# A change to a kernel

A Trainium2 kernel in raw Bass for eight cores. Each change is traced through the code before it is run; then its result is given, and at the end why.

## The inputs

From the reference program:

~~~python
kernel_name = 'mk_seq_preln_d1_jaxref_1024_aaff14'
def setup_inputs(seed: int = 0):
    np.random.seed(seed)
    _w = jnp.asarray
    def _L0_attn_setup():
        import jax, jax.numpy as jnp
        import numpy as np
        def _zoh_discretize(log_A, B_param, log_dt):
            dt = jnp.exp(log_dt)
            A = -jnp.exp(log_A)
            Abar = jnp.exp(A * dt)
            eps = 1e-06
            small = jnp.abs(A) < eps
            denom = jnp.where(small, jnp.ones_like(A), A)
            frac = (Abar - 1.0) / denom
            frac = jnp.where(small, dt, frac)
            Bbar = frac * B_param
            return (Abar, Bbar)
        key = jax.random.key(seed)
        ks = jax.random.split(key, 7)
        B, L, D, N = (4, 4096, 1024, 64)
        x = jax.random.normal(ks[0], (B, L, D), dtype=jnp.float32)
        W_in = jax.random.normal(ks[1], (N, D), dtype=jnp.float32) * (1.0 / np.sqrt(D))
        W_out = jax.random.normal(ks[2], (D, N), dtype=jnp.float32) * (1.0 / np.sqrt(N))
        log_A = jax.random.normal(ks[3], (N,), dtype=jnp.float32) * 0.02
        B_param = jax.random.normal(ks[4], (N,), dtype=jnp.float32) * 0.02
        C_param = jax.random.normal(ks[5], (N,), dtype=jnp.float32) * 0.02
        log_dt = jnp.float32(np.log(1.0))
        return {'x': x, 'W_in': W_in, 'W_out': W_out, 'log_A': log_A, 'B_param': B_param, 'C_param': C_param, 'log_dt': log_dt}
    _L0_attn_in = _L0_attn_setup()
    def _L0_ffn_setup():
        import jax, jax.numpy as jnp
        import numpy as np
        EMBED_DIM = 1024
        HIDDEN = 4 * EMBED_DIM
        BATCH, SEQ = (4, 4096)
        EPS = 1e-05
        def _quant_weight(w):
            s = jnp.clip(jnp.mean(jnp.abs(w)), EPS, None)
            wq = jnp.clip(jnp.round(w / s), -1.0, 1.0) * s
            return w + jax.lax.stop_gradient(wq - w)
        def _quant_act(x):
            scale = 127.0 / jnp.clip(jnp.max(jnp.abs(x), axis=-1, keepdims=True), EPS, None)
            xq = jnp.clip(jnp.round(x * scale), -128.0, 127.0) / scale
            return x + jax.lax.stop_gradient(xq - x)
        def _bitlinear(x, w):
            return jnp.einsum('bsi,oi->bso', _quant_act(x), _quant_weight(w))
        key = jax.random.key(seed)
        k1, k2, k3 = jax.random.split(key, 3)
        x = jax.random.normal(k1, (BATCH, SEQ, EMBED_DIM), dtype=jnp.float32)
        w1 = jax.random.normal(k2, (HIDDEN, EMBED_DIM), dtype=jnp.float32) * (1.0 / np.sqrt(EMBED_DIM))
        w2 = jax.random.normal(k3, (EMBED_DIM, HIDDEN), dtype=jnp.float32) * (1.0 / np.sqrt(HIDDEN))
        return {'x': x, 'w1': w1, 'w2': w2}
    _L0_ffn_in = _L0_ffn_setup()
    _d = {
        "L0_attn_x": _L0_attn_in["x"],
        "L0_attn_W_in": _L0_attn_in["W_in"],
        "L0_attn_W_out": _L0_attn_in["W_out"],
        "L0_attn_log_A": _L0_attn_in["log_A"],
        "L0_attn_B_param": _L0_attn_in["B_param"],
        "L0_attn_C_param": _L0_attn_in["C_param"],
        "L0_attn_log_dt": _L0_attn_in["log_dt"],
        "L0_ffn_w1": _L0_ffn_in["w1"],
        "L0_ffn_w2": _L0_ffn_in["w2"],
    }
    _x0 = _d["L0_attn_x"]
    _d["L0_attn_x"] = jax.random.normal(jax.random.fold_in(jax.random.key(seed), 1), (4, 8192, 1024), dtype=_x0.dtype)
    del _x0
    return _d
~~~

## The kernel

This version passes the check below. Parts that the changes do not touch are left out, as marked.

~~~python
import numpy as np
from contextlib import ExitStack
import concourse.bass as bass
import concourse.mybir as mybir
from concourse.bass_utils import run_bass_kernel_spmd
F32 = mybir.dt.float32
F16 = mybir.dt.float16
BF16 = mybir.dt.bfloat16
FP8 = mybir.dt.float8e4
AF = mybir.ActivationFunctionType
ALU = mybir.AluOpType
AX = mybir.AxisListType
B, L, D, N, H = 4, 8192, 1024, 64, 4096
NCORE = 8
FIRST, LATER = 33, 31
OWN = {False: FIRST, True: LATER}
RING = 17
NWT = 8
KB = 1024
EPS = 1e-5
MAGIC = 1536.0
TU = 2.0 ** -9
VE_TILES = {1: (0, 4, 5), 2: (0, 4)}
ORDER2 = (0, 1, 4, 2, 3, 5, 6, 7)
PAIR0 = 9
NX = 7
def build_nc():
    nc = bass.Bass("TRN2", target_bir_lowering=False)
    dr = {}
    for n, shp in [("xh", (FIRST, 128, D)), ("xo", (LATER, 128, D)),
# ... lines 31 to 33 left out
        dr[n] = nc.dram_tensor(n, list(shp), F32, kind="ExternalInput").ap()
    role_d = nc.dram_tensor("role", [1, 1], mybir.dt.int32, kind="ExternalInput").ap()
    out_d = nc.dram_tensor("out", [FIRST, 128, D], F32, kind="ExternalOutput").ap()
    def sb(name, cols, dt=F32, parts=128):
        return nc.alloc_sbuf_tensor(name, [parts, cols], dt).ap()
    BIG = sb("BIG", 200 * 256)
    VIEW = {dt: BIG.bitcast(dt) for dt in (F16, BF16, FP8)}
    VIEW[F32] = BIG
    SIZE = {F32: 4, F16: 2, BF16: 2, FP8: 1}
    def at(kb, cols, dt=F32, parts=128):
        o = kb * KB // SIZE[dt]
        return VIEW[dt][0:parts, o:o + cols]
# ... lines 46 to 48 left out
    t2g = [at(196, 4096, FP8)] + [at(4 * i, 4096, FP8) for i in range(7)]
    t2T = [t.rearrange("p (m d) -> p m d", m=4) for t in t2g]
    junk = t2g[0]
    ahead = at(144, 4096)
# ... lines 53 to 83 left out
    tb = [[a.rearrange("p (k n) -> p k n", k=4) for a in r] for r in tb_f]
    def k2T_of(c):
        return k2Te[c] if c < 2 else k2T[c % 2]
    def x_of(c):
        return xs[c % NX]
    def a2_of(c, n=1):
        return a2[:, (c + 3) % 4:(c + 3) % 4 + n]
    def two(t, c, n=1):
        return t[:, (c + 1) % 2:(c + 1) % 2 + n]
    def mv_of(c):
        return mvo[c] if c < 2 else mv[c % 2]
    def ve_of(c):
        return veo[c] if c < 2 else ve[c % 2]
    def inv_of(c):
        return invo[c] if c < 2 else inv[c % 2]
    def xb_of(c):
        return xbe[c] if c < 2 else x_of(c)
    def xn_of(c):
        return xne[c] if c < 2 else xns[c % 2]
    def xnT_of(c):
        return (xnTe[c] if c < 2 else xnTs[c % 2]).rearrange("p (k t) -> p k t", k=8)
    def h_of(c):
        return h[0] if c == 0 else h[(c + 1) % 2]
# ... lines 107 to 116 left out
    sm = sb("sm", 142)
    def s1(i, n=1):
        return sm[:, i:i + n]
    st = s1(0, 12).rearrange("p (a s) -> p a s", a=2)
    mv = [s1(12 + 2 * i, 2) for i in range(4)]
    ve = [s1(20 + i) for i in range(4)]
    inv = [s1(24 + i) for i in range(4)]
    nb1 = [s1(28 + i) for i in range(2)]
    mv2, ve2, inv2 = s1(30, 2), s1(32), s1(33)
    amx, cl, rr, q1 = [s1(34 + i) for i in range(4)]
    am4, sc2, am2, cl2, r2 = s1(99, 8), s1(42, 2), s1(108, 2), s1(110, 2), s1(112, 2)
    magic, nmagic = s1(107), s1(114)
    a1 = [s1(46 + i) for i in range(4)]
    a2 = s1(50, 4)
    cw, nhalf, s1o, s2o, wsum, sbuf_s = [s1(54 + i) for i in range(6)]
    dtc, mcol, g0, g1, h0 = [s1(60 + i) for i in range(5)]
    wab = s1(116, 18)
    mvo, veo, invo = [s1(134 + 2 * i, 2) for i in range(2)], [s1(138 + i) for i in range(2)], [s1(140 + i) for i in range(2)]
    st3 = s1(74, 12).rearrange("p (a s) -> p a s", a=2)
    wab2 = s1(86, 8)
    tu, rs = s1(95), s1(96)
    CN = ["expA", "Aneg", "lnab", "Abar", "am1", "mask", "d1", "den", "rden",
          "f0", "f1", "f3", "Bbar", "CB"]
    cblk = sb("cblk", len(CN), F32, 64)
    col = {n: cblk[:, i:i + 1] for i, n in enumerate(CN)}
    pw = nc.alloc_psum_tensor("pw", [128, 2048], F32).ap()
    pr = nc.alloc_psum_tensor("pr", [128, 512], F32).ap()
    pout, pout2 = pw[:, 0:1024], pw[:, 1024:2048]
    pm1 = [pw[:, 1024:1536], pw[:, 1536:2048], pr]
    pp = [pw[:, 0:512], pw[:, 1024:1536]]
    pq = [pw[:, 512:1024], pw[:, 1536:2048]]
    py = nc.alloc_psum_tensor("py", [128, 1024], F32).ap()
    pu = nc.alloc_psum_tensor("pu", [128, 512], F32).ap()
    ptot = pu[:, 256:257]
    pmean = pu[0:64, 264:265]
    SEMS = (["par", "winl", "wtl", "wol", "gp", "ea", "lnab", "abar", "zoh", "winT",
             "pve", "pinv", "pP", "pG", "h0", "tot1", "tot2", "thr1", "thr2",
             "abs1", "abs2", "pab", "sg1", "sg2", "q1", "q2", "ms", "u", "scan", "hb", "y", "x2",
             "ve1", "rstd", "inv1", "xn", "ve2", "inv2", "k1", "mm1", "gelu", "k2h", "k2", "mm2", "out"]
            + [f"xr{i}" for i in range(RING)] + [f"w{i}" for i in range(NWT)]
            + ["xe0", "xe1"] + [f"xl{i}" for i in range(2, NX)] + [f"xm{i}" for i in range(NX)] + [f"od{i}" for i in range(NX)]
            + [f"{n}{i}" for n in ("xT", "kT", "hT") for i in range(2)]
            + ["wp", "id", "pxn", "exn", "pk1", "ek1", "hs", "tsum", "t3", "ssum"]
            + [f"M{i}" for i in range(1, 8)] + ["sn1", "sn2", "sn3", "a11", "a12", "a22"]
            + ["g11", "g12", "g21", "g22"])
    with ExitStack() as ctx:
        S = {n: ctx.enter_context(nc.semaphore(n)) for n in SEMS}
        block = ctx.enter_context(nc.Block())
        def wait_xT(eng, c):
            if c < 2:
                eng.wait_ge(S["exn"], c + 1)
            else:
                eng.wait_ge(S[f"xT{c % 2}"], 16 * (c // 2))
        def wait_kT(eng, c):
            if c < 2:
                eng.wait_ge(S["ek1"], c + 1)
            else:
                eng.wait_ge(S[f"kT{c % 2}"], 16 * (c // 2))
        def wait_xb(eng, c, later):
            if c < 2:
                eng.wait_ge(S[f"xe{c}"], 32 if later else 16)
            else:
                eng.wait_ge(S[f"xl{c}" if c < NX else f"xm{c % NX}"], 16 * max(1, c // NX))
        def first_half(c):
            return xpl[c] if c < 2 else xr[c % RING]
        def wait_xh(eng, c):
            if c < 2:
                eng.wait_ge(S[f"xe{c}"], 16)
            else:
                eng.wait_ge(S[f"xr{c % RING}"], 16 * (c // RING + (1 if c % RING >= 2 else 0)))
        def hT_count(c):
            return 16 * (c // 2 + 1 + c % 2)
        def pairs(own):
            return (own - PAIR0) // 2
        def load_w1(sp, i, p):
            sp.dma_start(out=wtile[i][:, p * 1024:(p + 1) * 1024],
                         in_=dr["w1t"][i, p]).then_inc(S[f"w{i}"], 16)
        def sync_program(sp, later):
            own = OWN[later]
            if later:
                part = 8
                for c in range(2, FIRST):
# ... lines 199 to 201 left out
                    if c == 7:
                        sp.dma_start(out=win_f, in_=dr["win"][:, :]).then_inc(S["winl"], 16)
                    if c >= RING and c % 2:
                        load_w1(sp, part // 4, part % 4)
                        part += 1
# ... lines 207 to 209 left out
                for p in range(part, 4 * NWT):
                    if p == 24:
                        sp.wait_ge(S["pG"], RING + 4)
                    elif p == 28:
                        sp.wait_ge(S["pG"], RING + 8)
                    load_w1(sp, p // 4, p % 4)
# ... lines 216 to 226 left out
            def txn(c):
                sp.wait_ge(S["xn"], c + 1)
                if c >= 2:
                    sp.wait_ge(S["u"], c - 1)
                sp.dma_start_transpose(out=xnT_of(c), in_=xn_of(c)).then_inc(S[f"xT{c % 2}"], 16)
            def tk1(c):
                sp.wait_ge(S["k1"], c + 1)
                if c == 2:
                    sp.wait_ge(S["hT1"], 32)
                if c < PAIR0 + 2:
                    sp.wait_ge(S["mm1"], 8 * (c - 1))
                else:
                    sp.wait_ge(S["M4"], 4 * ((c - PAIR0) // 2))
                sp.dma_start_transpose(out=k1Th[c % 2], in_=k1s[c % 2]).then_inc(S[f"kT{c % 2}"], 16)
            def tk2(c):
                sp.wait_ge(S["k2"], c + 1)
                if c == 0:
                    sp.wait_ge(S["k2h"], 2)
                elif c == 1:
                    sp.wait_ge(S["hT0"], 16)
                    for i in range(2):
# ... lines 248 to 250 left out
                else:
                    sp.wait_ge(S["mm2"], c - 1)
                sp.dma_start_transpose(out=k2T_of(c), in_=k2b[c % 2]).then_inc(S[f"hT{c % 2}"], 16)
            def load(c):
                if c < NX:
                    sp.wait_ge(S["q2"], {2: 2, 3: 5, 4: 5, 5: 7, 6: 7}[c])
                    sp.dma_start(out=x_of(c), in_=dr["xo" if later else "xh"][c]).then_inc(S[f"xl{c}"], 16)
                elif c < own:
                    sp.wait_ge(S[f"od{c % NX}"], 16 * (c // NX))
                    sp.dma_start(out=x_of(c), in_=dr["xo" if later else "xh"][c]).then_inc(S[f"xm{c % NX}"], 16)
            tk2(0)
            tk2(1)
# ... lines 263 to 307 left out
        def _(sp):
            sp.dma_start(out=pcol, in_=dr["pcol"][:, :]).then_inc(S["par"], 16)
            sp.dma_start(out=prow, in_=dr["prow"][:, :]).then_inc(S["par"], 16)
            for c in range(2):
                sp.dma_start(out=xpl[c], in_=dr["xh"][c]).then_inc(S[f"xe{c}"], 16)
            sp.dma_start(out=winT_f, in_=dr["winT"][:, :]).then_inc(S["wtl"], 16)
            sp.dma_start(out=wout_f, in_=dr["woutT"][:, :]).then_inc(S["wol"], 16)
            for p in range(8):
                load_w1(sp, p // 4, p % 4)
            role = sp.value_load(role_d[0:1, 0:1])
            with sp.If(role == 1):
                sync_program(sp, True)
            with sp.Else():
                sync_program(sp, False)
        def gpsimd_program(g, later):
            own = OWN[later]
            if later:
                for c in range(FIRST):
                    g.wait_ge(S["pve"], c + 1)
                    if c >= 4:
                        g.wait_ge(S["pP"], c - 3)
                    g.tensor_tensor(inv[c % 4], ve[c % 4], nhalf, ALU.pow).then_inc(S["pinv"], 1)
            def inv1(c):
                g.wait_ge(S["ve1"], c + 1)
                if c >= 2:
                    g.wait_ge(S["xn"], c - 1)
                g.tensor_tensor(inv_of(c), ve_of(c), nhalf, ALU.pow).then_inc(S["rstd"], 1)
                g.wait_ge(S["rstd"], c + 1)
                g.tensor_scalar(nb1[c % 2], mv_of(c)[:, 0:1], inv_of(c), -1.0, op0=ALU.mult,
                                op1=ALU.mult).then_inc(S["inv1"], 1)
            def inv2_(c):
                g.wait_ge(S["ve2"], c + 1)
                if c >= 1:
                    g.wait_ge(S["k1"], c)
                g.tensor_tensor(inv2, ve2, nhalf, ALU.pow).then_inc(S["inv2"], 1)
            def store(c):
                g.wait_ge(S["out"], c + 1)
                g.dma_start(out=out_d[c], in_=x_of(c)).then_inc(S[f"od{c % NX}"], 16)
            inv1(0)
            inv1(1)
            inv2_(0)
            inv2_(1)
            inv1(2)
            inv1(3)
            inv2_(2)
            inv1(4)
            inv2_(3)
            store(0)
            inv1(5)
            store(1)
            inv1(6)
            inv2_(4)
            inv2_(5)
            for b in range(4, 7):
                store(b - 2)
                inv1(b + 3)
                inv2_(b + 2)
            store(5)
            inv1(10)
            inv2_(9)
            inv1(11)
            inv2_(10)
            for q in range(pairs(own)):
                c0, c1 = PAIR0 + 2 * q, PAIR0 + 2 * q + 1
                store(c1 - 4)
                if c1 + 2 < own:
                    inv1(c1 + 2)
                if c0 + 4 < own:
                    inv1(c0 + 4)
                if c0 + 2 < own:
                    inv2_(c0 + 2)
                if c1 + 2 < own:
                    inv2_(c1 + 2)
                store(c0 - 2)
            for c in range(own - 3, own):
                store(c)
            for i in range(NX):
                g.wait_ge(S[f"od{i}"], 16 * len(range(i, own, NX)))
        @block.gpsimd
        def _(g):
            g.iota(pos, pattern=[[-128, FIRST]], base=FIRST * 128 - 1, channel_multiplier=-1,
                   allow_small_or_imprecise_dtypes=True)
            g.memset(ones, 1.0)
            g.memset(nhalf, -0.5)
            g.memset(tu, TU)
            g.memset(magic, MAGIC)
            g.memset(nmagic, -MAGIC)
            g.memset(wab, 0.0)
            g.iota(ident_f, pattern=[[-1, 128]], base=0, channel_multiplier=1,
                   allow_small_or_imprecise_dtypes=True)
            g.drain().then_inc(S["gp"], 1)
            role = g.value_load(role_d[0:1, 0:1])
            with g.If(role == 1):
                gpsimd_program(g, True)
            with g.Else():
                gpsimd_program(g, False)
        def scalar_program(s, later):
            own = OWN[later]
            s.wait_ge(S["par"], 32)
            s.activation(dtc, pcol[:, 3:4], AF.Exp, bias=0.0, scale=1.0)
            s.activation(col["expA"], pcol[0:64, 0:1], AF.Exp, bias=0.0, scale=1.0)
            if later:
                s.activation(expA_r, prow, AF.Exp, bias=0.0, scale=1.0)
            s.drain().then_inc(S["ea"], 1)
            s.wait_ge(S["lnab"], 1)
            s.wait_ge(S["gp"], 1)
            s.activation(col["Abar"], col["lnab"], AF.Exp, bias=0.0, scale=1.0)
            s.drain().then_inc(S["abar"], 1)
            def absum(src, col, sem):
                s.activation(junk[:, 0:src.shape[1]], src, AF.Abs, bias=0.0, scale=1.0,
                             accum_out=col, saturate=False)
                s.drain().then_inc(S[sem], 1)
            def absum1(w, part=4096):
                s.wait_ge(S[f"w{w}"], 64)
                i = 4 * w if w < 3 else 9 + w
                absum(wtile[w][:, 0:part], wab[:, i:i + 1], "abs1")
            def absum1q(i):
                s.wait_ge(S[f"w{i // 4}"], 64)
                absum(wtile[i // 4][:, i % 4 * 1024:(i % 4 + 1) * 1024], wab[:, i:i + 1], "abs1")
            def absum2(w):
                s.wait_ge(S[f"w{w}"], 80)
                absum(wtile[w], wab2[:, w:w + 1], "abs2")
            def absum2_ahead():
                s.wait_ge(S["wp"], 16)
                absum(ahead, wab2[:, 7:8], "abs2")
            if later:
                for c in range(FIRST):
                    s.activation(ech[c % 2], lnab_r, AF.Exp, bias=0.0, scale=pos[:, c:c + 1])
                    s.drain()
                    s.wait_ge(S["pinv"], c + 1)
                    if c >= 2:
                        s.wait_ge(S["pG"], c - 1)
                    s.activation(pch[c % 2], ech[c % 2], AF.Copy, bias=0.0,
                                 scale=inv[c % 4]).then_inc(S["pP"], 1)
                    if 4 <= c < 28 and c % 2 == 0:
                        absum1q((c - 4) // 2)
            def floor_clip(which, w):
                s.activation(wtile[w], wtile[w], AF.Relu, bias=tu, scale=cw)
                s.drain().then_inc(S[f"sg{which}"], 1)
            def gelu(c, gi):
                G = 8 * c + gi
                s.wait_ge(S["mm1"], G + 1)
                if gi == 0:
                    if c == 0:
                        s.wait_ge(S["k1"], 2)
                        s.wait_ge(S["ek1"], 2)
                    elif c == 2:
                        s.wait_ge(S["q2"], 6)
                    else:
                        s.wait_ge(S["k2h"], 1 if c == 1 else c - 1)
                        if c == 3:
                            s.wait_ge(S["hT1"], 32)
                s.activation(h_of(c)[:, gi * 512:(gi + 1) * 512], pm1[G % 3], AF.Gelu,
                             bias=0.0, scale=a1[c % 4]).then_inc(S["gelu"], 1)
            def xnorm(c):
                s.wait_ge(S["inv1"], c + 1)
                wait_xb(s, c, later)
                if c < 2:
                    if later:
                        s.wait_ge(S["pG"], 29)
                else:
                    s.wait_ge(S["q2"], 4)
                    if c >= 4:
                        s.wait_ge(S[f"xT{c % 2}"], 16 * (c // 2 - 1))
                s.activation(xn_of(c), xb_of(c), AF.Identity, bias=nb1[c % 2],
                             scale=inv_of(c)).then_inc(S["xn"], 1)
            def hbf(c):
                s.wait_ge(S["scan"], c + 1)
                if c >= 2:
                    s.wait_ge(S["y"], c - 1)
                s.copy(hb_s[c % 2], h_s[c % 2]).then_inc(S["hb"], 1)
            def k1evict(c):
                s.wait_ge(S["pk1"], c + 1)
                s.copy(k1T[c], (pout2 if c else pout).rearrange("p (k t) -> p k t", k=8)).then_inc(S["ek1"], 1)
            s.activation(s1(97), nhalf, AF.Gelu, bias=0.0, scale=1.0)
            if not later:
                absum1(0)
# ... lines 485 to 501 left out
                absum1(3)
                absum1(4)
                k1evict(0)
                absum1(5)
                absum1(6)
                k1evict(1)
            absum1(7, 2048)
            s.wait_ge(S["thr1"], 1)
            floor_clip(1, 1)
            floor_clip(1, 2)
            floor_clip(1, 3)
            gelu(0, 0)
            gelu(0, 1)
            absum2_ahead()
            floor_clip(1, 6)
            gelu(0, 2)
            gelu(0, 3)
            floor_clip(1, 7)
            for gi in range(4, 8):
                gelu(0, gi)
            absum2(0)
            for gi in range(3):
                gelu(1, gi)
            absum2(1)
            for gi in range(3, 6):
                gelu(1, gi)
            absum2(2)
            gelu(1, 6)
            gelu(1, 7)
            absum2(5)
            absum2(6)
            s.wait_ge(S["thr2"], 1)
            for w in (1, 2, 3, 5, 6):
                floor_clip(2, w)
            xnorm(2)
            floor_clip(2, 7)
            hbf(2)
            xnorm(3)
            def k2scaled(c):
                s.wait_ge(S["hs"], c - 2)
                s.wait_ge(S[f"hT{c % 2}"], hT_count(c - 2))
                s.activation(k2h[c % 2], h_of(c), AF.Identity, bias=magic,
                             scale=two(sc2, c)).then_inc(S["k2h"], 1)
            def k2int(c):
                s.wait_ge(S["k2h"], c + 1)
                s.activation(k2b[c % 2], k2h[c % 2], AF.Identity, bias=nmagic,
                             scale=1.0).then_inc(S["k2"], 1)
            def k2round(c):
                k2scaled(c)
                k2int(c)
            hbf(3)
            xnorm(4)
            for gi in range(6):
                gelu(2, gi)
            xnorm(5)
            gelu(2, 6)
            gelu(2, 7)
            for gi in range(3):
                gelu(3, gi)
            hbf(4)
            gelu(3, 3)
            gelu(3, 4)
            gelu(3, 5)
            hbf(5)
            gelu(3, 6)
            gelu(3, 7)
            xnorm(6)
            k2round(3)
# ... lines 570 to 594 left out
            def part(c, j, d):
                return h_of(c)[:, j * 1024 + d * 512:j * 1024 + (d + 1) * 512]
            def keep(g, src, dst, made, sem):
                s.wait_ge(S[made], g + 1)
                s.copy(dst, src).then_inc(S[sem], 1)
            def gelu_in(g, c, j, d, added, sem):
                s.wait_ge(S[added], g + 1)
                s.activation(part(c, j, d), part(c, j, d), AF.Gelu, bias=0.0,
                             scale=a1[c % 4]).then_inc(S[sem], 1)
            for q in range(pairs(own)):
                c0, c1 = PAIR0 + 2 * q, PAIR0 + 2 * q + 1
                def sn1(j):
                    keep(4 * q + j, pp[j % 2], part(c0, j, 0), "M1", "sn1")
                def sn2(j):
                    keep(4 * q + j, pp[j % 2], part(c0, j, 1), "M6", "sn2")
                def sn3(j):
                    keep(4 * q + j, pp[j % 2], part(c1, j, 1), "M7", "sn3")
                def g11(j):
                    gelu_in(4 * q + j, c0, j, 0, "a11", "g11")
                def g12(j):
                    gelu_in(4 * q + j, c0, j, 1, "a12", "g12")
                def g22(j):
                    gelu_in(4 * q + j, c1, j, 1, "a22", "g22")
                def g21(j):
                    s.wait_ge(S["M4"], 4 * q + j + 1)
                    s.activation(part(c1, j, 0), pp[j % 2], AF.Gelu, bias=0.0,
                                 scale=a1[c1 % 4]).then_inc(S["g21"], 1)
# ... lines 622 to 662 left out
        def _(s):
            role = s.value_load(role_d[0:1, 0:1])
            with s.If(role == 1):
                scalar_program(s, True)
            with s.Else():
                scalar_program(s, False)
        def vector_program(v, later):
            own = OWN[later]
            D_ = v.drain
# ... lines 672 to 683 left out
            def token_stats(c):
                wait_xh(v, c)
                xx = first_half(c)
                v.bn_stats(st[:, 0, :], xx[:, 0:512])
                v.bn_stats(st[:, 1, :], xx[:, 512:1024]); D_()
                if c >= 4:
                    v.wait_ge(S["pG"], c - 3)
                v.bn_aggr(mv[c % 4], st); D_()
                v.tensor_scalar(ve[c % 4], mv[c % 4][:, 1:2], EPS, None,
                                op0=ALU.add).then_inc(S["pve"], 1)
            if later:
                token_stats(0)
                token_stats(1)
            v.wait_ge(S["abar"], 1)
            v.tensor_scalar(abt, ones[0:64, :], col["Abar"], None, op0=ALU.mult)
            v.tensor_scalar(col["am1"], col["Abar"], -1.0, None, op0=ALU.add)
            v.tensor_scalar(col["mask"], col["expA"], 1e-6, None, op0=ALU.is_lt); D_()
            v.tensor_tensor(col["d1"], col["mask"], col["Aneg"], ALU.mult)
            v.tensor_scalar(col["f1"], col["mask"], dtc[0:64, 0:1], None, op0=ALU.mult); D_()
            v.tensor_tensor(col["d1"], col["Aneg"], col["d1"], ALU.subtract); D_()
            v.tensor_tensor(col["den"], col["d1"], col["mask"], ALU.add); D_()
            v.reciprocal(col["rden"], col["den"]); D_()
            v.tensor_tensor(col["f0"], col["am1"], col["rden"], ALU.mult); D_()
            v.tensor_tensor(col["f3"], col["mask"], col["f0"], ALU.mult); D_()
            v.tensor_tensor(col["f3"], col["f0"], col["f3"], ALU.subtract); D_()
            v.tensor_tensor(col["f3"], col["f3"], col["f1"], ALU.add); D_()
            v.tensor_tensor(col["Bbar"], col["f3"], pcol[0:64, 1:2], ALU.mult); D_()
            v.tensor_tensor(col["CB"], col["Bbar"], pcol[0:64, 2:3], ALU.mult)
# ... lines 712 to 719 left out
            def stats(c):
                wait_xb(v, c, later)
                x = xb_of(c)
                v.bn_stats(st[:, 0, :], x[:, 0:512])
                v.bn_stats(st[:, 1, :], x[:, 512:1024]); D_()
                if c >= 2:
                    v.wait_ge(S["inv1"], c - 1)
                v.bn_aggr(mv_of(c), st); D_()
                v.tensor_scalar(ve_of(c), mv_of(c)[:, 1:2], EPS, None,
                                op0=ALU.add).then_inc(S["ve1"], 1)
            def scan(c):
                v.wait_ge(S["u"], c + 1)
                if c >= 2:
                    v.wait_ge(S["hb"], c - 1)
                ini = h0[0:64, :] if c == 0 else h_s[(c - 1) % 2][:, 127:128]
                v.tensor_tensor_scan(h_s[c % 2], abt, pu[0:64, 0:128], ini,
                                     op0=ALU.mult, op1=ALU.add)
                D_().then_inc(S["scan"], 1)
            def mix(c):
                addy(c)
                requant(c)
            def addy(c):
                v.wait_ge(S["y"], c + 1)
                v.tensor_tensor(x_of(c), xb_of(c), py, ALU.add)
                D_().then_inc(S["x2"], 1)
            def requant(c):
                xx = x_of(c)
                xc, k1h, k1b = (xce, k1he, k1be[c]) if c < 2 else (xcs, k1s[c % 2], k1s[c % 2])
                v.bn_stats(st3[:, 0, :], xx[:, 0:512])
                v.bn_stats(st3[:, 1, :], xx[:, 512:1024]); D_()
                v.bn_aggr(mv2, st3); D_()
                if c >= 1:
                    v.wait_ge(S["inv2"], c)
                v.tensor_scalar(ve2, mv2[:, 1:2], EPS, None, op0=ALU.add).then_inc(S["ve2"], 1)
                if c > PAIR0 + 2:
                    v.wait_ge(S["M4"], 4 * ((c - PAIR0) // 2))
# ... lines 756 to 766 left out
                if c >= 4:
                    v.wait_ge(S[f"kT{c % 2}"], 16 * (c // 2 - 1))
                v.tensor_scalar(k1h, xc, q1, MAGIC, op0=ALU.mult, op1=ALU.add); D_()
                v.tensor_scalar(k1b, k1h, -MAGIC, None, op0=ALU.add)
                D_().then_inc(S["k1"], 1)
            def hmax(c, j):
                if c < PAIR0:
                    v.wait_ge(S["gelu"], 8 * c + 2 * j + 2)
                else:
                    done = 4 * ((c - PAIR0) // 2) + j + 1
                    v.wait_ge(S["g11" if c % 2 else "g21"], done)
                    v.wait_ge(S["g12" if c % 2 else "g22"], done)
                v.tensor_reduce(am4[:, 4 * ((c + 1) % 2) + j:4 * ((c + 1) % 2) + j + 1],
                                h_of(c)[:, j * 1024:(j + 1) * 1024], AX.X,
                                ALU.max, apply_absolute_value=True)
            def hscale(c, n=1):
# ... lines 783 to 789 left out
                if c >= 2:
                    v.tensor_scalar(a2_of(c, n), f, s2o, None, op0=ALU.mult)
                else:
                    v.tensor_copy(a2_of(c, n), f)
                D_()
                if c < 3:
# ... lines 796 to 798 left out
            def hquant(c):
                hscale(c)
                if c == 1:
                    for i in range(2):
                        v.tensor_scalar(k2h1[i], h_of(1)[:, 2048 * i:2048 * i + 2048], two(sc2, 1), MAGIC,
                                        op0=ALU.mult, op1=ALU.add); D_()
                    D_().then_inc(S["k2h"], 1)
                    for i in range(2):
                        v.tensor_scalar(k2b1[i], k2h1[i], -MAGIC, None, op0=ALU.add)
                    D_().then_inc(S["k2"], 1)
                    return
                if c == 2:
                    v.wait_ge(S["mm2"], 2)
                v.tensor_scalar(k2h[c % 2], h_of(c), two(sc2, c), MAGIC, op0=ALU.mult, op1=ALU.add)
                D_().then_inc(S["k2h"], 1)
                v.tensor_scalar(k2b[c % 2], k2h[c % 2], -MAGIC, None,
                                op0=ALU.add)
                D_().then_inc(S["k2"], 1)
            def fin(c):
                v.wait_ge(S["mm2"], c + 1)
                po = pout if c < PAIR0 - 2 or c % 2 else pout2
                v.scalar_tensor_tensor(x_of(c), po, a2_of(c), x_of(c),
                                       op0=ALU.mult, op1=ALU.add).then_inc(S["out"], 1)
            def absum(w, lo, hi, dst, loaded):
                v.wait_ge(S[f"w{w}"], loaded)
                v.tensor_reduce(dst, wtile[w][:, lo:hi], AX.X, ALU.add, apply_absolute_value=True)
            def threshold(which, wa, so):
                D_()
                v.tensor_reduce(wsum, wa, AX.X, ALU.add)
                D_().then_inc(S["ms"], 1)
                v.wait_ge(S[f"tot{which}"], 1)
                v.tensor_scalar(sbuf_s, ptot, 1.0 / (H * D), EPS, op0=ALU.mult, op1=ALU.max); D_()
                v.reciprocal(rs, sbuf_s); D_()
                v.tensor_scalar(cw, rs, TU, None, op0=ALU.mult)
                D_().then_inc(S[f"thr{which}"], 1)
                v.tensor_scalar(so, sbuf_s, 1.0 / (127.0 * TU), None, op0=ALU.mult)
            def ternary(which, w, dst):
                D_()
                if w in VE_TILES[which]:
                    v.tensor_scalar(wtile[w], wtile[w], cw, TU, op0=ALU.mult, op1=ALU.min); D_()
                    if which == 1 and w == 4:
                        v.wait_ge(S["abs2"], 1)
                    v.tensor_scalar(dst[w], wtile[w], -TU, None, op0=ALU.max,
                                    saturate=False).then_inc(S[f"q{which}"], 1)
                else:
                    v.wait_ge(S[f"sg{which}"], w - sum(i < w for i in VE_TILES[which]) + 1)
                    v.tensor_scalar(dst[w], wtile[w], 2 * TU, -TU, op0=ALU.min, op1=ALU.add,
                                    saturate=False).then_inc(S[f"q{which}"], 1)
            def xevict(c):
                v.wait_ge(S["pxn"], c + 1)
                v.tensor_copy(xnT_of(c), (pout2 if c else pout).rearrange("p (k t) -> p k t",
                                                                         k=8)).then_inc(S["exn"], 1)
            stats(0)
            stats(1)
            if later:
# ... lines 854 to 859 left out
                v.scalar_tensor_tensor(gscr[:, 512:1024], py[0:64, 512:1024], mcol[0:64, :],
                                       win_f[:, 512:1024], op0=ALU.subtract, op1=ALU.mult,
                                       accum_out=g1[0:64, :]); D_()
                v.tensor_tensor(h0[0:64, :], g0[0:64, :], g1[0:64, :], ALU.add)
            else:
                v.memset(h0[0:64, :], 0.0)
            D_().then_inc(S["h0"], 1)
            xevict(0)
            xevict(1)
            scan(0)
            scan(1)
            mix(0)
            mix(1)
            absum(7, 2048, 4096, wab[:, 17:18], 64)
            v.wait_ge(S["abs1"], 17 if later else 8)
            threshold(1, wab, s1o)
            D_()
            for c in range(2):
                v.tensor_scalar(a1[c], a1[c], s1o, None, op0=ALU.mult)
            D_()
            for w in range(8):
                ternary(1, w, t1g)
            for j in range(4):
                hmax(0, j)
            hquant(0)
            absum(3, 0, 4096, wab2[:, 3:4], 80)
            absum(4, 0, 4096, wab2[:, 4:5], 80)
            for j in range(4):
                hmax(1, j)
            hquant(1)
            v.wait_ge(S["abs2"], 6)
            threshold(2, wab2, s2o)
            D_()
            for c in range(2):
                v.tensor_scalar(a2_of(c), a2_of(c), s2o, None, op0=ALU.mult)
            for i, w in enumerate(ORDER2):
                ternary(2, w, t2g)
                if i == 4:
                    stats(2)
            scan(2)
            fin(0)
            stats(3)
            mix(2)
            scan(3)
            stats(4)
            mix(3)
            def wdiff(j, i):
                b11, b21 = t1g[2 * j][:, 0:2048], t1g[2 * j][:, 2048:4096]
                b12, b22 = t1g[2 * j + 1][:, 0:2048], t1g[2 * j + 1][:, 2048:4096]
                D_()
                if i == 0:
                    v.tensor_tensor(tb_f[j][0], b12, b11, ALU.subtract, saturate=False)
                elif i == 1:
                    v.tensor_tensor(tb_f[j][1], b22, tb_f[j][0], ALU.subtract, saturate=False)
                else:
                    v.tensor_tensor(tb_f[j][2], b21, tb_f[j][1], ALU.subtract,
                                    saturate=False).then_inc(S["tsum"], 1)
            def wdiff3(j):
                b12, b22 = t1g[2 * j + 1][:, 0:2048], t1g[2 * j + 1][:, 2048:4096]
                v.wait_ge(S["mm1"], 8 * (PAIR0 - 1) + 2 * j + 2)
                D_()
                v.tensor_tensor(b12, b22, b12, ALU.subtract, saturate=False).then_inc(S["t3"], 1)
            def xsums(q):
                c0 = PAIR0 + 2 * q
                a1x = [k1Th[1][:, 4 * i:4 * i + 4, :] for i in range(2)]
                a2x = [k1Th[0][:, 4 * i:4 * i + 4, :] for i in range(2)]
                wait_kT(v, c0)
                wait_kT(v, c0 + 1)
                v.tensor_tensor(sa[0], a2x[0], a2x[1], ALU.add)
                D_().then_inc(S["ssum"], 1)
                v.tensor_tensor(sa[1], sa[0], a1x[0], ALU.subtract)
                D_().then_inc(S["ssum"], 1)
                v.tensor_tensor(sa[2], a1x[0], a2x[0], ALU.subtract).then_inc(S["ssum"], 1)
                v.tensor_tensor(sa[3], a1x[1], sa[1], ALU.subtract).then_inc(S["ssum"], 1)
            def addto(g, c, j, d, src, made, kept, sem):
                o = h_of(c)[:, j * 1024 + d * 512:j * 1024 + (d + 1) * 512]
                v.wait_ge(S[made], g + 1)
                v.wait_ge(S[kept], g + 1)
                v.tensor_tensor(o, src, o, ALU.add).then_inc(S[sem], 1)
            stats(5)
            hmax(2, 0)
# ... lines 941 to 947 left out
            hquant(2)
            fin(1)
            stats(6)
            hmax(3, 0)
# ... lines 952 to 959 left out
            for b in range(4, 7):
                fin(b - 2)
                stats(b + 3)
                hmax(b, 0)
# ... lines 964 to 972 left out
                wdiff(b - 3, 2)
            fin(5)
            stats(10)
            hmax(7, 0)
# ... lines 977 to 992 left out
            for q in range(pairs(own)):
                c0, c1 = PAIR0 + 2 * q, PAIR0 + 2 * q + 1
                def add11(j):
                    addto(4 * q + j, c0, j, 0, pr, "M2", "sn1", "a11")
                def add22(j):
                    addto(4 * q + j, c1, j, 1, pq[j % 2], "M5", "sn3", "a22")
                def add12(j):
                    addto(4 * q + j, c0, j, 1, pq[j % 2], "M3", "sn2", "a12")
                nxt = (c0 + 2, c1 + 2)
                fin(c1 - 4)
                add11(0)
                if q == 0:
# ... lines 1005 to 1012 left out
                if c1 + 2 < own:
                    stats(c1 + 2)
                add22(1)
                add11(2)
                hmax(c1, 0)
                add12(1)
                add22(2)
                hmax(c0, 0)
                add11(3)
                if c0 + 4 < own:
                    stats(c0 + 4)
                add12(2)
                hmax(c1, 1)
                add22(3)
                if nxt[1] < own:
                    scan(nxt[1])
                if nxt[0] < own:
                    addy(nxt[0])
                hmax(c0, 1)
                hmax(c1, 2)
                add12(3)
                hmax(c0, 2)
                hmax(c1, 3)
                hmax(c0, 3)
                hscale(c0, 2)
                if nxt[0] < own:
                    requant(nxt[0])
                if nxt[1] < own:
                    mix(nxt[1])
                fin(c0 - 2)
                if c1 + 2 < own:
                    xsums(q + 1)
            for c in range(own - 3, own):
                fin(c)
        @block.vector
        def _(v):
            role = v.value_load(role_d[0:1, 0:1])
            with v.If(role == 1):
                vector_program(v, True)
            with v.Else():
                vector_program(v, False)
        def tensor_program(t, later):
            own = OWN[later]
            t.wait_ge(S["gp"], 1)
            if later:
                for c in range(FIRST):
                    t.wait_ge(S["pP"], c + 1)
                    wait_xh(t, c)
                    xx = first_half(c)
                    a, z = c == 0, c == FIRST - 1
                    t.matmul(py[0:64, 0:512], pch[c % 2], xx[:, 0:512], start=a, stop=z)
                    t.matmul(py[0:64, 512:1024], pch[c % 2], xx[:, 512:1024], start=a, stop=z)
                    t.matmul(pmean, pch[c % 2], mv[c % 4][:, 0:1], start=a,
                             stop=z).then_inc(S["pG"], 1)
            def total(which):
                t.wait_ge(S["ms"], which)
                t.matmul(ptot, ones, wsum, start=True, stop=True).then_inc(S[f"tot{which}"], 1)
            def mm1(c, lo=0, hi=8):
                if lo == 0:
                    wait_kT(t, c)
                for gi in range(lo, hi):
                    G = 8 * c + gi
                    if c == 0:
                        t.wait_ge(S["q1"], gi + 1)
                    if G >= 3:
                        t.wait_ge(S["gelu"], G - 2)
                    for k in range(8):
                        m = t.matmul(pm1[G % 3], (k1T if c < 2 else k1Th)[c % 2][:, k, :], t1T[gi][:, k, :],
                                     start=(k == 0), stop=(k == 7))
                    m.then_inc(S["mm1"], 1)
            def mmu(c):
                wait_xT(t, c)
                if c == 0:
                    t.wait_ge(S["winT"], 1)
                else:
                    t.wait_ge(S["scan"], c)
                xt = xnT_of(c)
                for k in range(8):
                    m = t.matmul(pu[0:64, 0:128], winT[:, k * 64:(k + 1) * 64], xt[:, k, :],
                                 start=(k == 0), stop=(k == 7))
                m.then_inc(S["u"], 1)
            def mmy(c):
                t.wait_ge(S["hb"], c + 1)
                if c >= 1:
                    t.wait_ge(S["x2"], c)
                else:
                    t.wait_ge(S["h0"], 1)
                t.matmul(py[:, 0:512], hb_s[c % 2], woct[:, 0:512], start=True, stop=True)
                t.matmul(py[:, 512:1024], hb_s[c % 2], woct[:, 512:1024], start=True,
                         stop=True).then_inc(S["y"], 1)
            def mm2(c, lo=0, hi=32):
                po = pout if c < PAIR0 - 2 or c % 2 else pout2
                period = (c - PAIR0) // 2 + 1
                bank = 3 if c % 2 else 4
                if lo == 0:
                    t.wait_ge(S[f"hT{c % 2}"], hT_count(c))
                    if c >= PAIR0 - 2 and period < pairs(own):
                        t.wait_ge(S["g21"], 4 * period + bank)
                        t.wait_ge(S["a12"], 4 * period + bank)
                    elif c >= PAIR0 - 2:
                        t.wait_ge(S["out"], c - 1)
                    elif c >= 1:
                        t.wait_ge(S["out"], c)
                for n in range(lo, hi):
                    if c == 0 and n % 4 == 0:
                        t.wait_ge(S["q2"], n // 4 + 1)
                    w = ORDER2[n // 4]
                    for d in range(2):
                        i = t.matmul(po[:, d * 512:(d + 1) * 512], k2T_of(c)[:, 4 * w + n % 4, :],
                                     t2T[w][:, n % 4, d * 512:(d + 1) * 512],
                                     start=(n == 0), stop=(n == 31))
                if hi == 32:
                    i.then_inc(S["mm2"], 1)
            def turn(src, dst, sem):
                for k in range(8):
                    m = t.matmul(dst[:, k * 128:(k + 1) * 128], src[:, k * 128:(k + 1) * 128], ident,
                                 start=True, stop=True)
                m.then_inc(S[sem], 1)
            t.wait_ge(S["id"], 1)
            t.wait_ge(S["xn"], 1)
            turn(xn_of(0), pout, "pxn")
            t.wait_ge(S["xn"], 2)
            turn(xn_of(1), pout2, "pxn")
            mmu(0)
            mmu(1)
            mmy(0)
            mmy(1)
            t.wait_ge(S["k1"], 1)
            turn(k1be[0], pout, "pk1")
            t.wait_ge(S["k1"], 2)
            turn(k1be[1], pout2, "pk1")
            total(1)
            t.wait_ge(S["ek1"], 2)
            mm1(0)
            mm1(1)
            total(2)
            mm2(0, 0, 24)
            mmu(2)
            mm2(0, 24, 32)
            mmy(2)
            mm2(1, 0, 24)
            mmu(3)
            mm2(1, 24, 32)
            mmy(3)
            mm1(2)
            mmu(4)
            mm1(3, 0, 4)
            mmy(4)
            mmu(5)
            mm1(3, 4, 8)
            mm2(2, 0, 16)
            mmy(5)
            mm2(2, 16, 32)
            mmu(6)
            for b in range(4, 7):
                mm1(b, 0, 4)
                mmy(b + 2)
                mm1(b, 4, 8)
                mmu(b + 3)
                mm2(b - 1)
            mm1(7, 0, 4)
            mmy(9)
            mm1(7, 4, 8)
            mmu(10)
            mm1(8, 0, 4)
            mmy(10)
            mm1(8, 4, 8)
            mm2(6)
            def prod(bank, a, w, start, sem):
                for k in range(4):
                    m = t.matmul(bank, a[:, k, :], w[:, k, :], start=start and k == 0,
                                 stop=k == 3, skip_group_check=not start)
                m.then_inc(S[sem], 1)
            for q in range(pairs(own)):
                c0, c1 = PAIR0 + 2 * q, PAIR0 + 2 * q + 1
                a11, a12 = k1Th[1][:, 0:4, :], k1Th[1][:, 4:8, :]
                a22 = k1Th[0][:, 4:8, :]
                def m1(j):
                    if j == 0:
                        wait_kT(t, c0)
                        t.wait_ge(S["out"], PAIR0 - 2 if q == 0 else c0 - 3)
                    elif j == 1 and q == 0:
                        t.wait_ge(S["gelu"], 8 * PAIR0)
                    elif j == 1:
                        t.wait_ge(S["out"], c1 - 3)
                    else:
                        t.wait_ge(S["g21"], 4 * q + j - 1)
                    prod(pp[j % 2], a11, t1T[2 * j][:, 0:4, :], True, "M1")
                def m5(j):
                    t.wait_ge(S["ssum"], 4 * q + 1)
                    t.wait_ge(S["tsum"], j + 1)
                    if j >= 2:
                        t.wait_ge(S["a12"], 4 * q + j - 1)
                    prod(pq[j % 2], sa[0], tb[j][0], True, "M5")
                def m2(j):
                    if q == 0 and j == 0:
                        t.wait_ge(S["gelu"], 8 * PAIR0)
                    else:
                        t.wait_ge(S["a11"], 4 * q + j)
                    prod(pr, a12, t1T[2 * j][:, 4:8, :], True, "M2")
                def m6(j):
                    t.wait_ge(S["ssum"], 4 * q + 2)
                    t.wait_ge(S["sn1"], 4 * q + j + 1)
                    prod(pp[j % 2], sa[1], tb[j][1], False, "M6")
                def m7(j):
                    t.wait_ge(S["ssum"], 4 * q + 3)
                    t.wait_ge(S["t3"], j + 1)
                    t.wait_ge(S["sn2"], 4 * q + j + 1)
                    prod(pp[j % 2], sa[2], t1T[2 * j + 1][:, 0:4, :], False, "M7")
                def m3(j):
                    t.wait_ge(S["ssum"], 4 * q + 4)
                    t.wait_ge(S["a22"], 4 * q + j + 1)
                    prod(pq[j % 2], sa[3], t1T[2 * j + 1][:, 4:8, :], False, "M3")
                def m4(j):
                    t.wait_ge(S["sn3"], 4 * q + j + 1)
                    prod(pp[j % 2], a22, tb[j][2], False, "M4")
# ... lines 1229 to 1233 left out
                m6(0)
                m1(1)
                m5(1)
                m7(0)
                if nxt[0] < own:
                    mmu(nxt[0])
                m2(1)
                m6(1)
                m4(0)
                m3(0)
                m7(1)
                for j in (2, 3):
                    m1(j)
                    m5(j)
                    m2(j)
                    m6(j)
                    m4(j - 1)
                    m3(j - 1)
                    m7(j)
                    if j == 2 and nxt[0] < own:
                        mmy(nxt[0])
                if nxt[1] < own:
                    mmu(nxt[1])
                mm2(late, 0, 4)
                m4(3)
                m3(3)
                mm2(late, 4, 16)
                if nxt[1] < own:
                    mmy(nxt[1])
                mm2(late, 16, 32)
                mm2(c1 - 2)
            mm2(own - 2)
            mm2(own - 1)
        @block.tensor
        def _(t):
            role = t.value_load(role_d[0:1, 0:1])
            with t.If(role == 1):
                tensor_program(t, True)
            with t.Else():
                tensor_program(t, False)
    return nc
def kernel(**inputs):
    def f32(a):
        return np.ascontiguousarray(np.asarray(a, np.float32))
    xs = f32(inputs["L0_attn_x"]).reshape(B, L // 128, 128, D)
    w1 = f32(inputs["L0_ffn_w1"])
    w2 = f32(inputs["L0_ffn_w2"])
    w1t = np.ascontiguousarray(w1.reshape(8, 512, 8, 128).transpose(0, 3, 2, 1).reshape(NWT, 128, 4, 1024)
                               .transpose(0, 2, 1, 3))
    w2t = np.ascontiguousarray(w2.reshape(1024, 8, 4, 128).transpose(1, 3, 2, 0).reshape(NWT, 128, 4, 1024)
                               .transpose(0, 2, 1, 3))
    win = f32(inputs["L0_attn_W_in"])
    winT = np.ascontiguousarray(win.reshape(N, 8, 128).transpose(2, 1, 0)).reshape(128, 8 * N)
    woutT = np.ascontiguousarray(f32(inputs["L0_attn_W_out"]).T)
    logA = f32(inputs["L0_attn_log_A"])
    Bp = f32(inputs["L0_attn_B_param"])
    Cp = f32(inputs["L0_attn_C_param"])
    logdt = f32(inputs["L0_attn_log_dt"]).reshape(())
    prow = np.ascontiguousarray(np.broadcast_to(logA[None, :], (128, N)))
    nc = build_nc()
    in_maps = []
    for i in range(NCORE):
        later = i % 2
        pcol = np.zeros((128, 8), np.float32)
        pcol[0:N, 0] = logA
# ... lines 1299 to 1313 left out
~~~

## The check

Each version is built for the chip and then run in the instruction-level simulator with its race detector on. The run must end, and the outputs must be finite and agree with the reference within bounds. A version can fail by a data race, a semaphore race, a deadlock, NaN or inf, wrong values, a read of memory that it has not written, or a refusal by the build. The simulator fills memory that was never written with NaN and refuses most reads of bytes that still belong to an earlier tile. The race detector takes semaphore waits and drains, with what follows from them, as order. Queue order serves between TensorE's matmuls and transposes, except in the row-tile case below; on another engine it does not order a compute instruction's write after an earlier compute instruction's read, whatever the distance. It also counts as data races, when nothing orders them, two engines on one PSUM bank and 32-partition quadrant, reads included; two matmuls from different row tiles of one tiling mode into one bank and quadrant; and two Pool instructions in which different Q7 cores both read or both write the same 16 partitions, the cores being counted from each operand's start partition. A wait on an engine's compute instruction covers its earlier compute instructions. Most reads of SBUF or PSUM bytes last written under another tensor's name are refused, padding included.

## Change 1, to the kernel above

~~~diff
--- before.py
+++ after.py
@@ -347,6 +347,8 @@
             inv1(1)
             inv2_(0)
             inv2_(1)
+            g.wait_ge(S["thr2"], 1)
+            g.tensor_tensor(s1(98), tu, nhalf, ALU.pow)
             inv1(2)
             inv1(3)
             inv2_(2)
@@ -379,10 +381,15 @@
                 if c1 + 2 < own:
                     inv2_(c1 + 2)
                 store(c0 - 2)
-            for c in range(own - 3, own):
+            for c in range(own - 3, own - 1):
                 store(c)
+            for d in range(2):
+                g.wait_ge(S["out"], own + d)
+                g.dma_start(out=out_d[own - 1, :, d * 512:(d + 1) * 512],
+                            in_=x_of(own - 1)[:, d * 512:(d + 1) * 512]).then_inc(
+                                S[f"od{(own - 1) % NX}"], 16)
             for i in range(NX):
-                g.wait_ge(S[f"od{i}"], 16 * len(range(i, own, NX)))
+                g.wait_ge(S[f"od{i}"], 16 * (len(range(i, own, NX)) + (i == (own - 1) % NX)))
         @block.gpsimd
         def _(g):
             g.iota(pos, pattern=[[-128, FIRST]], base=FIRST * 128 - 1, channel_multiplier=-1,
@@ -439,8 +446,10 @@
                         s.wait_ge(S["pG"], c - 1)
                     s.activation(pch[c % 2], ech[c % 2], AF.Copy, bias=0.0,
                                  scale=inv[c % 4]).then_inc(S["pP"], 1)
-                    if 4 <= c < 28 and c % 2 == 0:
+                    if 4 <= c < 20 and c % 2 == 0:
                         absum1q((c - 4) // 2)
+                    elif c >= 26 and c % 2 == 0:
+                        absum1q((c - 10) // 2)
             def floor_clip(which, w):
                 s.activation(wtile[w], wtile[w], AF.Relu, bias=tu, scale=cw)
                 s.drain().then_inc(S[f"sg{which}"], 1)
@@ -533,8 +542,9 @@
             s.wait_ge(S["thr2"], 1)
             for w in (1, 2, 3, 5, 6):
                 floor_clip(2, w)
+            s.wait_ge(S["w7"], 80)
+            floor_clip(2, 7)
             xnorm(2)
-            floor_clip(2, 7)
             hbf(2)
             xnorm(3)
             def k2scaled(c):
@@ -896,8 +906,8 @@
                 ternary(2, w, t2g)
                 if i == 4:
                     stats(2)
+            fin(0)
             scan(2)
-            fin(0)
             stats(3)
             mix(2)
             scan(3)
@@ -1042,8 +1052,14 @@
                 fin(c0 - 2)
                 if c1 + 2 < own:
                     xsums(q + 1)
-            for c in range(own - 3, own):
+            for c in range(own - 3, own - 1):
                 fin(c)
+            po = pout if (own - 1) % 2 else pout2
+            for d in range(2):
+                half = x_of(own - 1)[:, d * 512:(d + 1) * 512]
+                v.wait_ge(S["mm2"], own + d)
+                v.scalar_tensor_tensor(half, po[:, d * 512:(d + 1) * 512], a2_of(own - 1), half,
+                                       op0=ALU.mult, op1=ALU.add).then_inc(S["out"], 1)
         @block.vector
         def _(v):
             role = v.value_load(role_d[0:1, 0:1])
@@ -1146,13 +1162,13 @@
             mm1(0)
             mm1(1)
             total(2)
-            mm2(0, 0, 24)
+            mm2(0)
             mmu(2)
-            mm2(0, 24, 32)
+            mm2(1, 0, 4)
             mmy(2)
-            mm2(1, 0, 24)
+            mm2(1, 4, 28)
             mmu(3)
-            mm2(1, 24, 32)
+            mm2(1, 28, 32)
             mmy(3)
             mm1(2)
             mmu(4)
@@ -1263,7 +1279,15 @@
                 mm2(late, 16, 32)
                 mm2(c1 - 2)
             mm2(own - 2)
-            mm2(own - 1)
+            t.wait_ge(S[f"hT{(own - 1) % 2}"], hT_count(own - 1))
+            t.wait_ge(S["out"], own - 2)
+            po = pout if (own - 1) % 2 else pout2
+            for d in range(2):
+                for n in range(32):
+                    i = t.matmul(po[:, d * 512:(d + 1) * 512], k2T_of(own - 1)[:, n, :],
+                                 t2T[n // 4][:, n % 4, d * 512:(d + 1) * 512],
+                                 start=(n == 0), stop=(n == 31))
+                i.then_inc(S["mm2"], 1)
         @block.tensor
         def _(t):
             role = t.value_load(role_d[0:1, 0:1])
~~~

### Trace

1. The hunks in order.
   - Pool: new wait on `thr2`, and a pow into `s1(98)` before `inv1(2)`.
   - Pool: the store of tile own-1 is split in two column halves on `od{(own-1)%7}`, with waits `out` own and own+1, and the final wait is raised.
   - Scalar (later): `absum1q` is rescheduled over c; touches `junk`, `wab`, `abs1`.
   - Scalar: `floor_clip(2, 7)` moves before `xnorm(2)`, behind a wait `w7` >= 80.
   - Vector: `fin(0)` moves before `scan(2)`.
   - Vector: the last `fin` is split in halves.
   - Tensor: `mm2(0)` is made whole; `mm2(1)` is cut 0-4, 4-28, 28-32 around `mmy(2)` and `mmu(3)`.
   - Tensor: the last `mm2` runs one d at a time with two `mm2` increments.

2. Pool pow. Is column 98 free? The printed columns near it are `wab2` 86-93, `tu` 95, `rs` 96, the Gelu warm-up in 97 and `am4` 99-106. Nothing printed names 98, and nobody reads it. `tu` and `nhalf` are Pool memsets before `g.drain()`. The result is (2^-9)^-0.5, about 22.6, finite. All operands start at partition 0, so each Q7 core stays on its own sixteen partitions. The operands are in SBUF, legal for Pool.

3. Can the `thr2` wait block a producer of `thr2`? `threshold(2)` needs `abs2` >= 6: scalar sums ahead, 0, 1, 2, 5, 6. Those need `mm1`, `gelu` and loads, and on Vector `hquant(1)`. None needs `inv1(2)`. Pool's next step waits `ve1` >= 3, made by `stats(2)` inside the second ternary loop, after `thr2` anyway. No cycle.

4. `absum1q` counts. Before: c = 4..26 even gives i = 0..11. After: c = 4..18 gives 0..7, then c = 26, 28, 30, 32 gives (c-10)//2 = 8, 9, 10, 11. Twelve calls again, on the same columns, so `v.wait_ge(S["abs1"], 17 ...)` is still 12 + tiles 3 to 7. Tile 2 needs `w2` >= 64: parts 8-11 are issued at sync c = 17, 19, 21, 23. The old code required this at c = 20, so c = 26 asks no earlier progress. `junk` is now written as late as c = 32, yet `absum1(7, 2048)` writes it later still, so the region was already scalar scratch across that time. Each call ends in a drain.

5. `floor_clip(2, 7)`. It reads and rewrites `wtile[7]`, whose second weights must have landed. The reload lies in the left-out part of `sync_program`. First pass: four `load_w1` parts give 64; a single second load gives 80, the figure that `absum2` and the Vector absums use for other tiles. Could `w7` stay at 64? The reload cannot be the `ahead` copy: the guard `if which == 1 and w == 4: v.wait_ge(S["abs2"], 1)` protects that sum before `t1g[4]` is written. The text that increments `w7` is not printed, so it remains unverified; the uniform scheme points to 80.

6. Could the reload hang behind `xnorm(2)` now? The old floor clip had no direct `w7` wait and came after `xnorm(2)`, which waits `xl2`, and `load(2)` follows `tk2(0)` and `tk2(1)` on sync. `load(2)` needs `q2` >= 2, and 6 needs `q2` >= 7. ORDER2 puts tile 7 last, so `q2` reaches 7 with clips 1, 2, 3, 5, 6, all issued before the new wait. `ternary(2, 7)` needs `sg2` >= 7-2+1 = 6, the sixth clip. `load(2)`, `stats(2)` and `tk2(0)`, `tk2(1)` are therefore reachable without the moved clip.

7. Tensor and Vector in the new order. `mm2(0)` waits `q2` up to 8 and `hT0`; neither needs `u` or `xn` of tile 2. Vector ends the ternaries, then `fin(0)` waits `mm2` >= 1, met by `mm2(0)`, which now has no `mmu` inside. Tensor goes to `mmu(2)`: `scan` >= 2 is old, and `xT0` >= 16 comes from `xnorm(2)`, which needs `inv1` >= 3, from Pool after `stats(2)`. Then `mm2(1, 0, 4)` waits `out` >= 1. Is that held behind `scan(2)`? No, `fin(0)` is now ahead of it. Had the `fin` stayed behind, `scan(2)` would still get `u` = 3 from the earlier `mmu(2)`.

8. Continuing: `scan(2)` gives `scan` 3, `hbf(2)` gives `hb` 3, `mmy(2)` gives `y` 3. Vector meanwhile does `stats(3)` (`xl3`, `q2` >= 5), then `mix(2)`. Pool's `inv1(3)` uses `ve1` 4, then `inv2_(2)` uses `ve2` 3. Scalar's `xnorm(3)` follows `hbf(2)` and feeds `mmu(3)`, after `mm2(1, 4, 28)`. `scan(3)`, `hbf(3)`, `mmy(3)` with `x2` >= 3 close the chain. No loop.

9. Banks here: `mm2(0)` and `mm2(1)` both use `pout` (banks 0, 1 of `pw`); `out` >= 1 separates them. `mmu` is in `pu`, `mmy` in `py`, so the open group in `pout` keeps its bits; the Trainium skill's PSUM page ties a start flag to its own bank and quadrants. Vector's read of `ptot` in `pu` precedes `thr2` and hence the `q2` waits before `mmu(2)`. The slices of `mm2(1)` cover n = 0..31 once, with start at 0 and one increment at hi = 32.

10. `fin(0)` operands: `a2` scaled by `s2o` is followed by the drains in `ternary`. `x_of(0)` is not touched by `scan(2)`. The drain that `scan` ends with now comes after `fin(0)`, which does not need it.

11. Last `mm2`. own-1 is 32 or 30, even: `po` is `pout2` on both engines, as in `fin`. The old wait: for c = 32 the period is 12, not below pairs 12, so `out` >= c-1 = own-2; for 30 it is 11 against 11, the same. The new code waits own-2 and `hT_count(own-1)`. Index n pairs `k2T[:, n, :]` with `t2T[n//4][:, n%4]`, the same products in natural order. Starts are at n = 0 of each d, in banks 2 and 3 of `pw`.

12. Halves on Vector. After `mm2(own-2)` the count is own-1; d = 0 makes own, d = 1 makes own+1, matching `v.wait_ge(S["mm2"], own + d)`. Vector reads bank 2 while Tensor writes bank 3: different banks, so no collision of the kind the skill's PSUM page describes. `out` goes to own, own+1; Pool waits exactly these. The half-0 DMA reads columns 0-511 while Vector writes 512-1023, disjoint.

13. `od` counts. own = 33: slot 4 holds c = 4, 11, 18, 25, 32, five stores plus one = 96. own = 31: slot 2 holds 2, 9, 16, 23, 30, again 96. The two halves may be in flight on one semaphore, which the skill's DMA page warns of for intermediate values. The only wait after them is the full total, and `load(own-1)` waits 64, met before either half can exist. Neither fault applies.

14. Weighing: every traced order closes. The riskiest access is `floor_clip(2, 7)` on the reloaded `wtile[7]`, closed by `s.wait_ge(S["w7"], 80)`, provided the unprinted reload increments `w7`. If it does not, a hang would come first. The forecast is that the version passes.

Verdict before the run: it passes the check (chance of passing: 84 in 100).

### Result

The version passed the check. It also gave the right result on a Trainium2 chip.

## Why change 1 passed

A near version failed with a data race:

~~~text
RaceCondition: Single-core race (core 0)
READ(BIG) without proper synchronization with prior op WRITE(BIG) that updates w7 to 80, but this READ only waited on w7 >= 64. The prior op is SDMA packets on HWDGE queue of SP (qSPDynamicHW) engines 0,1,2,3,4,5,6,7,8,9,10,11,12,13,14,15 (#46 on engine 0).
Prior Instruction I-531 :  SP DMACopy out=[dt.float32@BIG_set+28672:[[51200, 128], [1024, 4], [1, 1024]]] in=[dt.float32@w2t_set+3670016:[[1024, 128], [131072, 4], [1, 1024]]] queue=qSPDynamicHW mode=Copy oob_is_err=True cce_op=AluOpType.bypass single_packet=False ant_dge_precooked=True  update:S[w7]+=16
[cut]
~~~

From that version to this one:

~~~diff
--- before.py
+++ after.py
@@ -541,6 +541,8 @@
             absum2(6)
             s.wait_ge(S["thr2"], 1)
-            for w in (1, 2, 3, 5, 6, 7):
+            for w in (1, 2, 3, 5, 6):
                 floor_clip(2, w)
+            s.wait_ge(S["w7"], 80)
+            floor_clip(2, 7)
             xnorm(2)
             hbf(2)
~~~

The most fragile place is the clip of the reloaded last tile. `floor_clip(2, 7)` reads and rewrites `wtile[7]`, and this change moves it ahead of `xnorm(2)`. The scalar engine sums the other tiles it clips behind `S[f"w{w}"]` >= 80 or leaves that to Vector. Tile 7's sum is taken from `ahead`, so no printed wait on w7 passes 64. The new `s.wait_ge(S["w7"], 80)` supplies the missing order.

The near version is the same clip in the loop `for w in (1, 2, 3, 5, 6, 7)` with no such wait. Its message names an SP DMA that raises w7 to 80 and a READ of BIG that waited only on w7 >= 64. The reader is not named; it is likely this activation. The 64 is the wait in `absum1(7, 2048)`.

In the earlier passing kernel `xnorm(2)` stood before the clip, and `wait_xb` in it waits xl2. That load is likely issued on SP after the reload, and both use 16 engines. The skill's DMA page says a semaphore increment lands after every earlier write from its engine, so xl2 at 16 covered the reload. That issue order is partly in left-out lines.

The rule, that a read of DMA data needs the full completion count or something that implies it, comes from the DMA page and the message.

The trace in hindsight. The forecast was right. Steps 5 and 6 decided it: step 5 tied the clip to w7 at 80, and step 6 showed that the wait cannot hold up the first seven q2 increments, `load(2)` or `stats(2)`. The counts in steps 4, 6, 11, 12 and 13 recompute: 12 calls, sg2 at 6, out at own-2, mm2 and out at own and own+1, od at 96. Step 5 rested on the unprinted reload and step 14 kept that as a proviso; the message settles it, since the DMA updates w7 to 80. The steps noted that the old clip followed `xnorm(2)` but did not say that xl2 was likely its protection.

To carry over. When an instruction that reads DMA-loaded bytes moves earlier past a wait on a later load, check whether that wait was its only cover for the reload, and whether a direct wait for the reload's full count replaces it.
